# A change to a kernel

A Trainium2 kernel in Tile. Each change is traced through the code before it is run; then its result is given, and at the end why.

## The inputs

From the reference program:

~~~python
kernel_name = 'mk_xattn_seq_d2_seqx_r4_f3f353'
~~~

The reference program's inputs, by name, type and shape:

~~~text
x: float32 [8, 100, 512]
ctx_2048: float32 [8, 361, 512]
L0_xattn_w_q: float32 [512, 512]
L0_xattn_w_k: float32 [512, 512]
L0_xattn_w_v: float32 [512, 512]
L0_xattn_w_o: float32 [512, 512]
L0_xattn_alpha: float32 []
L1_xattn_ln1_scale: float32 [512]
L1_xattn_ln1_offset: float32 [512]
L1_xattn_wq1: float32 [512, 2048]
L1_xattn_bq1: float32 [2048]
L1_xattn_wk1: float32 [512, 2048]
L1_xattn_bk1: float32 [2048]
L1_xattn_wv1: float32 [512, 2048]
L1_xattn_bv1: float32 [2048]
L1_xattn_wo1: float32 [2048, 512]
L1_xattn_bo1: float32 [512]
L1_xattn_bias_k1: float32 [1, 1, 16, 128]
L1_xattn_bias_v1: float32 [1, 1, 16, 128]
L1_xattn_ln2_scale: float32 [512]
L1_xattn_ln2_offset: float32 [512]
L1_xattn_wq2: float32 [512, 2048]
L1_xattn_bq2: float32 [2048]
L1_xattn_wk2: float32 [512, 2048]
L1_xattn_bk2: float32 [2048]
L1_xattn_wv2: float32 [512, 2048]
L1_xattn_bv2: float32 [2048]
L1_xattn_wo2: float32 [2048, 512]
L1_xattn_bo2: float32 [512]
L1_xattn_bias_k2: float32 [1, 1, 16, 128]
L1_xattn_bias_v2: float32 [1, 1, 16, 128]
L1_xattn_ln_mlp_scale: float32 [512]
L1_xattn_ln_mlp_offset: float32 [512]
L1_xattn_w_fc1: float32 [512, 2048]
L1_xattn_b_fc1: float32 [2048]
L1_xattn_w_fc2: float32 [2048, 512]
L1_xattn_b_fc2: float32 [512]
~~~

## The kernel

This version passes the check below. Parts that the changes do not touch are left out, as marked.

~~~python
import math
from contextlib import ExitStack
import concourse.bass as bass
import concourse.tile as tile
from concourse import mybir
from concourse.masks import make_identity
from concourse._compat import with_exitstack
F32 = mybir.dt.float32
AF = mybir.ActivationFunctionType
ALU = mybir.AluOpType
AX = mybir.AxisListType
PSUM = bass.MemoryType.PSUM
DRAM = bass.MemoryType.DRAM
B, L, S, D = 8, 100, 361, 512
H, K, F = 16, 128, 2048
P = 128
DT = D // P
S1 = S + 1
TS = S - 2 * P
QB = 2
NQ = QB * L
R = H * L
NG = 3
HEADS = ((0, 6), (6, 12), (12, 16))
ROWS = ((0, 576), (576, 1088), (1088, 1600))
PAIRS = ((64, 320), (576, 832), (1088, 1344))
WHOLE = ((0, 5), (5, 10), (10, 16))
LONE = 64
GWIDTH = 576
KH = 181
B11, B21, B22, T1, T2, T3, T4 = range(7)
A11, A12, A22, A13, A23, A33, M1, M2, M3, M4 = range(10)
LN_EPS = 1e-5
W_SLOTS, V_SLOTS, C_SLOTS, P_SLOTS = 6, 2, 2, 3
TURN_BEHIND = 30
QD = 32
class Ring:
    def __init__(self, pool, shape, tag, slots, fill):
        self.pool, self.shape, self.tag, self.slots, self.fill = pool, shape, tag, slots, fill
        self.order, self.left, self.tiles, self.next = [], {}, {}, 0
    def plan(self, key):
        if key not in self.left:
            self.order.append(key)
            self.left[key] = 0
        self.left[key] += 1
    def issue(self):
        while self.next < len(self.order):
            if self.next >= self.slots and self.left[self.order[self.next - self.slots]]:
                return
            key = self.order[self.next]
            name = "_".join(map(str, key))
            self.tiles[key] = self.pool.tile(self.shape, F32, tag=self.tag, name=name)
            self.fill(key, self.tiles[key])
            self.next += 1
    def used(self, key):
        self.left[key] -= 1
        if not self.left[key]:
            del self.tiles[key]
@with_exitstack
def two_cross_attentions(ctx: ExitStack, tc: tile.TileContext, a: dict, out: bass.AP):
    nc = tc.nc
    const = ctx.enter_context(tc.tile_pool(name="const", bufs=1))
    wpool = ctx.enter_context(tc.tile_pool(name="w", bufs=W_SLOTS))
    vpool = ctx.enter_context(tc.tile_pool(name="v", bufs=V_SLOTS))
    cpool = ctx.enter_context(tc.tile_pool(name="c", bufs=C_SLOTS))
    work = ctx.enter_context(tc.tile_pool(name="work", bufs=2))
    small = ctx.enter_context(tc.tile_pool(name="small", bufs=6))
    dram = ctx.enter_context(tc.tile_pool(name="scratch", bufs=1, space=DRAM))
    ps_s = ps_t = ps_mm = ctx.enter_context(tc.tile_pool(name="ps", bufs=8, space=PSUM))
    def psum(pool, shape, name):
        return pool.tile(shape, F32, tag=pool.name, name=name)
    cTd = [dram.tile([P, 7 * 2 * KH], F32, tag=f"cTd{b}", name=f"cTd{b}") for b in range(B)]
    cxd = [dram.tile([P, 10 * P], F32, tag=f"cxd{b}", name=f"cxd{b}") for b in range(B)]
    xd = [dram.tile([L, D], F32, tag=f"xd{b}", name=f"xd{b}") for b in range(B)]
    wod = {}
    for l in range(2):
        for cp in range(2):
            wod[l, cp] = dram.tile([P, 4, 8, P], F32, tag=f"wod{l}_{cp}", name=f"wod{l}_{cp}")
    wkd = {}
    for l in range(2):
        for p in range(H // 2):
            wkd[l, p] = dram.tile([P, 2 * D], F32, tag=f"wkd{l}_{p}", name=f"wkd{l}_{p}")
    sbd, pbd = {}, {}
    for l in range(2):
        for b in range(B):
            sbd[l, b] = dram.tile([1, R], F32, tag=f"sbd{l}_{b}", name=f"sbd{l}_{b}")
            pbd[l, b] = dram.tile([1, R], F32, tag=f"pbd{l}_{b}", name=f"pbd{l}_{b}")
    def rows_of(ap):
        return ap.rearrange("(c p) n -> p c n", p=P)
    def fill_w(key, t):
        if key[0] != "wqe" or key[1]:
            load_w(nc.sync, key, t)
    def load_w(queue, key, t):
# ... lines 94 to 111 left out
        elif kind == "wo":
            l, _, cp, block = key[1:]
            if block[0] == "S":
                nc.sync.dma_start(out=t.rearrange("p (h n) -> p h n", h=8), in_=wod[l, cp][:, S_PLACE[block]])
                return
            c, half = cp + 2 * (block == "A22"), int(block[2]) - 1
            src = a[f"L1_xattn_wo{l + 1}"][half * 1024 : (half + 1) * 1024, c * P : (c + 1) * P]
            src = src.rearrange("(h p) n -> p h n", p=P)
        elif kind == "f1":
            src = rows_of(a["L1_xattn_w_fc1"][:, key[2] * 256 : (key[2] + 1) * 256])
        elif kind == "f2":
            c, half = key[2:]
            src = a["L1_xattn_w_fc2"][half * 1024 : (half + 1) * 1024, c * P : (c + 1) * P]
            src = src.rearrange("(h p) n -> p h n", p=P)
        else:
            return
        return queue.dma_start(out=t.rearrange("p (c n) -> p c n", c=src.shape[1]), in_=src)
    def fill_ctx0(key, t):
        src = a["ctx_2048"][key[2]]
        t = t[:, : 3 * D].rearrange("p (k n) -> p k n", k=3)
        nc.sync.dma_start(out=t[:, :2, :], in_=src[: 2 * P].rearrange("(c p) n -> p c n", p=P))
        nc.sync.dma_start(out=t[:TS, 2, :], in_=src[2 * P :])
    def fill_ctx(key, t):
        if key[1] < 0:
            return fill_ctx0(key, t)
        src = a["ctx_2048"][key[2]]
        t = t.rearrange("p (m u n) -> p m u n", m=2, n=P)
        nc.sync.dma_start(out=t[:, :, A11, :], in_=src[:P].rearrange("p (m n) -> p m n", m=2)[:, :, :P])
        nc.sync.dma_start(
            out=t[:, :, A12:A13, :], in_=src[P : 2 * P].rearrange("p (m u n) -> p m u n", m=2, n=P)
        )
        nc.sync.dma_start(
            out=t[:TS, :, A13:A33, :], in_=src[2 * P :].rearrange("p (m u n) -> p m u n", m=2, n=P)
        )
        d = cxd[key[2]].rearrange("p (m u n) -> p m u n", m=2, n=P)
        nc.sync.dma_start(out=t[:, :, M1:, :], in_=d[:, :, 1:, :])
        nc.sync.dma_start(out=t[:TS, :, A33, :], in_=d[:TS, :, 0, :])
    def fill_cT(key, t):
        if key[1] >= 0:
            nc.sync.dma_start(out=t.rearrange("p u c s -> p (u c s)"), in_=cTd[key[2]])
    rings = {
        "ctx": Ring(cpool, [P, 20 * P], "ctx", C_SLOTS, fill_ctx),
        "ctx0": Ring(work, [P, 9 * GWIDTH // 2], "pT", 2, fill_ctx0),
        "cT": Ring(cpool, [P, 7, 2, KH], "cT", C_SLOTS, fill_cT),
        "w": Ring(wpool, [P, 1024], "w", W_SLOTS, fill_w),
        "v": Ring(vpool, [P, 1024], "v", V_SLOTS, fill_w),
    }
    def w4(key):
        return rings["w"].tiles[key].rearrange("p (c n) -> p c n", c=DT)
    def w8(key):
        return rings["w"].tiles[key].rearrange("p (h n) -> p h n", h=8)
    def w2(key):
        return rings["w"].tiles[key].rearrange("p (h n) -> p h n", h=2)
    units = []
    def unit(fn, *keys):
        return fn, keys
    def emit():
        for _, keys in units:
            for ring, key in keys:
                rings[ring].plan(key)
        for ring in rings.values():
            ring.issue()
        for fn, keys in units:
            fn()
            for ring, key in keys:
                rings[ring].used(key)
                rings[ring].issue()
    Z = const.tile([P, DT, QB, R], F32, tag="Z", name="Z")
    zf = Z.rearrange("p c b r -> p (c b r)")
    def carve(i):
        return zf[:, i * 2048 : (i + 1) * 2048].rearrange("p (c n) -> p c n", c=DT)
    wq0, wk0, wqk, wv0, wo0, woT = (carve(i) for i in range(6))
    qT0 = zf[:, :3200].rearrange("p (c n) -> p c n", c=DT)
    wvo = carve(2)
    O = const.tile([P, 2, 2, 8, NQ], F32, tag="O", name="O")
    of = O.rearrange("p i j h t -> p (i j h t)")
    x0 = []
    for tag, n in (("y", 3), ("pb", 2), ("h", 1), ("h", 1), ("hT", 1)):
        bufs = {} if tag == "h" else {"bufs": 1}
        t = work.tile([P, n * D], F32, tag=tag, name=f"x_{len(x0)}", **bufs)
        x0 += [t[:L, i * D : (i + 1) * D] for i in range(n)]
    for c in range(DT):
        rows = slice(c * P, (c + 1) * P)
        nc.sync.dma_start(out=wq0[:, c, :], in_=a["L0_xattn_w_q"][rows])
        nc.scalar.dma_start(out=wk0[:, c, :], in_=a["L0_xattn_w_k"][rows])
    for b in range(B):
        (nc.sync, nc.scalar)[b % 2].dma_start(out=x0[b], in_=a["x"][b])
    ident = const.tile([P, P], F32, tag="ident", name="ident")
    make_identity(nc, ident)
    alpha = const.tile([P, 1], F32, tag="alpha", name="alpha")
    nc.gpsimd.dma_start(out=alpha, in_=a["L0_xattn_alpha"].partition_broadcast(P))
    VA = ("bq1", "bk1", "bias_k1", "bv1", "bias_v1", "b_fc1")
    VC = ("bq2", "bk2", "bias_k2", "bv2", "bias_v2")
    VB = ("ln1_scale", "ln1_offset", "ln2_scale", "ln2_offset", "ln_mlp_scale", "ln_mlp_offset")
    VB += ("bo1", "bo2", "b_fc2")
    def rows_tile(names, n, i):
        t = zf[: len(names) * n, 12288 + i * P : 12288 + (i + 1) * P]
        for i, v in enumerate(names):
            v = a["L1_xattn_" + v]
            v = v.rearrange("o t h k -> (o t h) k") if len(v.shape) == 4 else v.rearrange("(h k) -> h k", k=P)
            nc.gpsimd.dma_start(out=t[i * n : (i + 1) * n, :], in_=v)
        return t
    rows_a = rows_tile(VA, H, 0)
    rows_c = rows_tile(VC, H, 1)
    rows_b = rows_tile(VB, DT, 2)
    vecs = const.tile([P, len(VA) + len(VC), H], F32, tag="vecs", name="vecs")
    vec_b = const.tile([P, len(VB), DT], F32, tag="vec_b", name="vec_b")
    vec = {v: vecs[:, i, :] for i, v in enumerate(VA + VC)}
    dv = const.tile([P, 2, H], F32, tag="dv", name="dv")
    dq = const.tile([P, 2, H], F32, tag="dq", name="dq")
    ones = const.tile([P, 1], F32, tag="ones", name="ones")
    nc.gpsimd.memset(ones, 1.0)
    bqs = const.tile([P, 2, H], F32, tag="bqs", name="bqs")
    E = const.tile([P, 2, DT, H], F32, tag="E", name="E")
    e0 = const.tile([H, 2], F32, tag="e0", name="e0")
    half = const.tile([L, 1], F32, tag="half", name="half")
    nc.gpsimd.memset(half, -0.5)
    mv = const.tile([L, B, 2], F32, tag="mv", name="mv")
    rstd = const.tile([L, B], F32, tag="rstd", name="rstd")
    pp = [const.tile([P, 2, 3 * P], F32, tag=f"p{i}", name=f"p{i}") for i in range(P_SLOTS)]
    for t in pp:
        nc.gpsimd.memset(t[:, :, S:], 0.0)
    def vectors():
        for names, t, n, dst in (
            (VA, rows_a, H, vecs[:, : len(VA), :]),
            (VC, rows_c, H, vecs[:, len(VA) :, :]),
            (VB, rows_b, DT, vec_b),
        ):
            m = len(names) * n
            pv = psum(ps_mm, [P, m], "pv")
            nc.tensor.transpose(pv, t, ident[:m, :m])
            nc.vector.tensor_copy(dst.rearrange("p n h -> p (n h)"), pv)
        for l in range(2):
            n = l + 1
            nc.vector.tensor_scalar(bqs[:, l, :], vec[f"bq{n}"], 1.0 / math.sqrt(K), None, ALU.mult)
            nc.vector.tensor_tensor(dv[:, l, :], vec[f"bias_v{n}"], vec[f"bv{n}"], ALU.subtract)
            nc.vector.tensor_tensor(dq[:, l, :], vec[f"bias_k{n}"], vec[f"bk{n}"], ALU.subtract)
            nc.vector.tensor_tensor(dq[:, l, :], dq[:, l, :], vec[f"bq{n}"], ALU.mult)
            pe = psum(ps_mm, [H, 1], f"pe{l}")
            nc.tensor.matmul(pe, dq[:, l, :], ones, start=True, stop=True)
            nc.vector.tensor_scalar(e0[:, l : l + 1], pe, 1.0 / math.sqrt(K), None, ALU.mult)
    count = [0]
    evacs = [0]
    def evacuate(dst, src):
        evacs[0] += 1
        if evacs[0] % 2:
            nc.vector.tensor_copy(dst, src)
        else:
            nc.scalar.copy(dst, src)
    def bias_score(p, rows, nsb):
        nc.gpsimd.tensor_copy(p[:rows, S:S1], nsb)
    def exps(name, p, sc, rows, n, nsb):
        nm = small.tile([P, 1], F32, tag="nm", name=f"nm_{name}")
        den = small.tile([P, 1], F32, tag="den", name=f"den_{name}")
        nc.vector.tensor_scalar(
            p[:rows, :S], sc[:rows, :S], -1.0, nsb, ALU.mult, ALU.min, accum_out=nm[:rows]
        )
        nc.scalar.activation(
            p[:rows, :n], p[:rows, :n], AF.Exp, bias=nm[:rows], scale=-1.0, accum_out=den[:rows]
        )
        return den
    def normalise(name, p, den, rows, n):
        rden = small.tile([P, 1], F32, tag="rden", name=f"rden_{name}")
        nc.vector.reciprocal(rden[:rows], den[:rows])
        nc.scalar.mul(p[:rows, :n], p[:rows, :n], rden[:rows])
    def transposed(name, p, rows, dst):
        pt = psum(ps_t, [P, 3, P], f"ppt_{name}")
        for k in range(3):
            nc.tensor.transpose(pt[:, k, :rows], p[:rows, k * P : (k + 1) * P], ident[:rows, :rows])
        evacuate(dst, pt[:, :, :rows])
    def turned(p, dst, tiles, rows, quarter):
        keys = slice(quarter * QD, (quarter + 1) * QD)
        src = p[:, :tiles, :].rearrange("p m (k j b) -> p m k j b", k=3, b=QD)
        dst = dst.rearrange("p k (m i a) -> p m k i a", m=tiles, a=QD)
        with tc.high_priority(offset=-TURN_BEHIND):
            for i in range(rows // QD):
                nc.vector.transpose(dst[keys, :, :, i, :], src[i * QD : (i + 1) * QD, :, :, quarter, :])
    xs, loads = {}, [0]
    def load_rows(b, src=None, tag="h"):
        xs[b] = work.tile([L, D], F32, tag=tag, name=f"xr_{b}_{loads[0]}")
        loads[0] += 1
        nc.sync.dma_start(out=xs[b], in_=xd[b] if src is None else src)
    def keep_rows(b):
        st = small.tile([L, 6], F32, tag="stats", name=f"stats_{b}")
        nc.vector.bn_stats(st, xs[b])
        nc.sync.dma_start(out=xd[b], in_=xs.pop(b))
        nc.vector.bn_aggr(mv[:, b, :], st)
        var = small.tile([L, 1], F32, tag="var", name=f"var_{b}")
        nc.vector.tensor_scalar(var, mv[:, b, 1:2], LN_EPS, None, ALU.add)
        nc.gpsimd.tensor_tensor(rstd[:, b : b + 1], var, half, ALU.pow)
    xT = of[:, : DT * B * L].rearrange("p (c n) -> p c n", c=DT)
    q0s = xT[:, :2, :]
    def first():
        nc.scalar.dma_start(out=wv0, in_=rows_of(a["L0_xattn_w_v"]))
        nc.scalar.dma_start(out=wo0, in_=rows_of(a["L0_xattn_w_o"]))
        pqk = [psum(ps_mm if m < 3 else ps_s, [P, D], f"pqk_{m}") for m in range(DT)]
        for c in range(DT):
            for m in range(DT):
                nc.tensor.matmul(
                    pqk[m], wq0[:, c, m * P : (m + 1) * P], wk0[:, c, :], start=(c == 0), stop=(c == DT - 1)
                )
        for m in range(DT):
            nc.scalar.mul(wqk[:, m, :], pqk[m], 1.0 / math.sqrt(D))
        for c in range(DT):
            for hf in range(2):
                pt = psum(ps_t, [P, 4 * L], f"px_{c}_{hf}")
                for n in range(4):
                    nc.tensor.transpose(
                        pt[:, n * L : (n + 1) * L], x0[4 * hf + n][:, c * P : (c + 1) * P], ident[:L, :L]
                    )
                nc.vector.tensor_copy(xT[:, c, hf * 4 * L : (hf + 1) * 4 * L], pt)
# ... lines 323 to 345 left out
    def ctx0(b):
        t = rings["ctx0" if b % 2 else "ctx"].tiles["ctx", -1, b]
        return t[:, : 3 * D].rearrange("p (k n) -> p k n", k=3)
    def ctx_sums(b):
        cx = ctx0(b).rearrange("p k (m u n) -> p k m u n", m=2, n=P)
        t = work.tile([P, 2, 5, P], F32, tag="pb", name=f"msum_{b}", bufs=1)
        nc.gpsimd.tensor_tensor(t[:, :, 1], cx[:, 0, :, 1], cx[:, 1, :, 1], ALU.add)
        nc.gpsimd.tensor_tensor(t[:, :, 2], t[:, :, 1], cx[:, 0, :, 0], ALU.subtract)
        nc.gpsimd.tensor_tensor(t[:, :, 3], cx[:, 0, :, 1], cx[:, 0, :, 0], ALU.subtract)
        nc.gpsimd.tensor_tensor(t[:, :, 4], cx[:, 1, :, 0], t[:, :, 2], ALU.subtract)
        nc.gpsimd.tensor_tensor(t[:TS, :, 0], cx[:TS, 2, :, 0], cx[:TS, 2, :, 1], ALU.subtract)
        out = cxd[b].rearrange("p (m u n) -> p m u n", m=2, n=P)
        tc.keep_in_program_order(nc.sync.dma_start(out=out[:, :, 1:, :], in_=t[:, :, 1:, :]))
        nc.sync.dma_start(out=out[:TS, :, 0, :], in_=t[:TS, :, 0, :])
    def ctx_transposed(b):
        ct, cx = rings["cT"].tiles["cT", -1, b], ctx0(b)
# ... lines 362 to 376 left out
        nc.vector.tensor_tensor(ct[:, T4], ct[:, B21], ct[:, T2], ALU.subtract)
        nc.sync.dma_start(out=cTd[b], in_=ct.rearrange("p u c s -> p (u c s)"))
    def plain_scores(sc, ct, q1, q2, q12):
        rows = q1.shape[2]
        for off, blocks in ((0, ((q1, B11), (q2, B21))), (KH, ((q1, T3), (q12, B22)))):
            n = 0
            for q, blk in blocks:
                for c in range(2):
                    nc.tensor.matmul(
                        sc[:rows, off : off + KH], q[:, c, :], ct[:, blk, c, :], start=(n == 0), stop=(n == 3)
                    )
                    n += 1
    den0 = {}
    def l0_scores(b):
        ct = rings["cT"].tiles["cT", -1, b]
        sc = psum(ps_s, [P, 2 * KH], f"sc0_{b}")
        cols = slice(b * L, (b + 1) * L)
        plain_scores(sc, ct, qT0[:, :2, cols], qT0[:, 2:, cols], q0s[:, :, cols])
        p = pp[b // 2 % P_SLOTS][:, b % 2, :]
        den0[b] = p, exps(f"0_{b}", p, sc, L, S, None)
    pT0, xc0 = {}, {}
    def l0_normed(b):
        p, den = den0[b]
        normalise(f"0_{b}", p, den, L, S)
    def l0_probs(b):
        p, _ = den0.pop(b)
        load_rows(b, a["x"][b])
        pT0[b] = work.tile([P, 3, P], F32, tag="sums", name=f"pT0_{b}")
        transposed(f"0_{b}", p, L, pT0[b][:, :, :L])
    def l0_mixed(b):
        cx, pT = ctx0(b), pT0.pop(b)
        xc0[b] = work.tile([P, DT, L], F32, tag=("y", "hT")[b % 2], name=f"xc_{b}", bufs=1)
        ps = psum(ps_mm, [P, DT, L], f"pxc_{b}")
        for c in range(DT):
            for t in range(3):
                w = TS if t == 2 else P
                nc.tensor.matmul(
                    ps[:, c, :], cx[:w, t, c * P : (c + 1) * P], pT[:w, t, :L], start=(t == 0), stop=(t == 2)
                )
        nc.scalar.copy(xc0[b], ps)
    def l0_out(b):
        xc = xc0.pop(b)
        ps = psum(ps_mm, [L, D], f"pd0_{b}")
        for c in range(DT):
            nc.tensor.matmul(ps, xc[:, c, :], wvo[:, c, :], start=(c == 0), stop=(c == DT - 1))
        nc.vector.scalar_tensor_tensor(xs[b], ps, alpha[:L], xs[b], ALU.mult, ALU.add)
        keep_rows(b)
    def key0(kind, b):
        return "ctx0" if kind == "ctx" and b % 2 else kind, (kind, -1, b)
    def layer0_units():
        res = [unit(first)]
        def turned(b):
            return [unit(lambda: ctx_transposed(b), key0("ctx", b), key0("cT", b))] if b < B else []
        def scored(b):
            return [unit(lambda: l0_scores(b), key0("cT", b))] if b < B else []
        def normed0(b):
            return [unit(lambda: l0_normed(b))] if b < B else []
        def weights(p):
            return [unit(lambda: bias_weights(p), ("w", ("wqe", 0, p)))] if p < H // 2 else []
        def summed(p):
            key = "w", ("wqe", 0, p)
            return [unit(lambda: bias_sums(0, p, dk0[0][:, p * 2 * K : (p + 1) * 2 * K], True), key)]
        res += turned(0) + scored(0) + [unit(out_weight)] + normed0(0) + [unit(vectors)] + turned(1)
        res += weights(0) + weights(1) + weights(2) + weights(3)
        for b in range(B):
            res.append(unit(lambda b=b: l0_probs(b)))
            res += scored(b + 1)
            res.append(unit(lambda b=b: l0_mixed(b), key0("ctx", b)))
            res.append(unit(lambda b=b: ctx_sums(b), key0("ctx", b)))
            res += turned(b + 2) + normed0(b + 1)
            res += weights(b + 4)
            if b == 0:
                res.append(unit(bias_vectors))
            res.append(unit(lambda b=b: l0_out(b)))
            for p in ((), (0, 1), (2, 3), (4,), (5,), (6,), (7,), ())[b]:
                res += summed(p)
        return res
    hTs = {}
    def normed(n, q, c):
        if c == 0:
            if n < 2:
                hTs[n, q] = work.tile([P, DT, NQ], F32, tag="hT", name=f"hT_{n}_{q}", bufs=1)
            elif q % 2 == 0:
                t = cpool.tile([P, 7 * 2 * KH], F32, tag="cT", name=f"hT_{n}_{q}")
# ... lines 461 to 463 left out
                hTs["mlp", q // 2] = t
            for j in range(QB):
                b = q * QB + j
                h = hTs["rows", j] = xs.pop(b)
                nc.vector.tensor_scalar(h, h, mv[:, b, 0:1], rstd[:, b : b + 1], ALU.subtract, ALU.mult)
        pt = psum(ps_t, [P, NQ], f"ph_{n}_{q}_{c}")
        for j in range(QB):
            nc.tensor.transpose(
                pt[:, j * L : (j + 1) * L], hTs["rows", j][:, c * P : (c + 1) * P], ident[:L, :L]
# ... lines 473 to 476 left out
    def broadcast(queue, out, l, name, cols):
        v = a[f"L1_xattn_{name}{l + 1}"]
        v = v.rearrange("o t h k -> (o t h k)") if len(v.shape) == 4 else v
        return queue.dma_start(out=out, in_=v[cols].partition_broadcast(P))
    def bias_sums(l, p, dk, pinned):
        w = w4(("wqe", l, p))
        for c in range(DT):
            for h in range(2):
                wh = w[:, c, h * K : (h + 1) * K]
                ins = nc.vector.scalar_tensor_tensor(
                    wh, wh, 1.0 / math.sqrt(K), dk[:, h * K : (h + 1) * K], ALU.mult, ALU.mult,
                    accum_out=E[:, l, c, 2 * p + h : 2 * p + h + 1],
                )
                if pinned:
                    tc.keep_in_program_order(ins)
    def bias_keys(l, p):
        cols = slice(p * 2 * K, (p + 1) * 2 * K)
        dk = work.tile([P, 2, 2 * K], F32, tag="h", name=f"dk_{l}_{p}")
        broadcast(nc.sync, dk[:, 0, :], l, "bias_k", cols)
        broadcast(nc.sync, dk[:, 1, :], l, "bk", cols)
        nc.gpsimd.tensor_tensor(dk[:, 0, :], dk[:, 0, :], dk[:, 1, :], ALU.subtract)
        bias_sums(l, p, dk[:, 0, :], False)
    dk0 = [zf[:, i * 2048 : (i + 1) * 2048] for i in (3, 4)]
    def bias_vectors():
        for t, name in zip(dk0, ("bias_k", "bk")):
            tc.keep_in_program_order(broadcast(nc.gpsimd, t, 0, name, slice(0, H * K)))
        tc.keep_in_program_order(nc.vector.tensor_tensor(dk0[0], dk0[0], dk0[1], ALU.subtract))
    def bias_weights(p):
        tc.keep_in_program_order(load_w(nc.gpsimd, ("wqe", 0, p), rings["w"].tiles["wqe", 0, p]))
    nsbs = {}
    def bias_scores(l, q):
        hT = hTs[l, q]
# ... lines 509 to 511 left out
        sT = work.tile([H, NQ], F32, tag="sT", name=f"sT_{l}_{q}", bufs=1)
        nc.vector.tensor_scalar(sT, ps, e0[:, l : l + 1], -1.0, ALU.add, ALU.mult)
        nsb = work.tile([P, QB, 13], F32, tag="nsb", name=f"nsb_{l}_{q}")
# ... lines 515 to 524 left out
    def wk_transposed(l, p):
        raw, wkT = w4(("wkr", l, p)), w2(("wkT", l, 0, p))
        for j in range(2):
            pt = psum(ps_t, [P, D], f"pwk_{l}_{p}_{j}")
            for c in range(DT):
                nc.tensor.transpose(pt[:, c * P : (c + 1) * P], raw[:, c, j * K : (j + 1) * K], ident)
            evacuate(wkT[:, j, :], pt)
        nc.sync.dma_start(out=wkd[l, p], in_=rings["w"].tiles["wkT", l, 0, p])
    qs = {}
    def queries(l, q, h):
# ... lines 535 to 544 left out
        qs[h] = work.tile([P, NQ], F32, tag="q", name=f"q_{l}_{q}_{h}", bufs=3)
# ... lines 546 to 559 left out
    pTs, probs, sums = {}, {}, {}
    def lone_tile(l, q, j):
        p = pp[count[0] % P_SLOTS]
        count[0] += 1
        nsb = nsbs[l, q][:LONE, j, 0:1]
        bias_score(p[:, 0, :], LONE, nsb)
        both = work.tile([P, 2, LONE], F32, tag="sums", name=f"both_{l}_{q}_{j}")
        nc.gpsimd.tensor_tensor(both, Z[:, :2, j, :LONE], Z[:, 2:, j, :LONE], ALU.add)
        sc = psum(ps_s, [P, 2 * KH], f"sc_{l}_{q}_{j}")
        plain_scores(sc, rings["cT"].tiles["cT", l, q * QB + j], Z[:, :2, j, :LONE], Z[:, 2:, j, :LONE], both)
        den = exps(f"{l}_{q}_{j}", p[:, 0, :], sc, LONE, S1, nsb)
        probs[l, q, j, 0] = p, [den], LONE
    def pair_sums(l, q, j, r):
        a1, a2 = Z[:, :, j, r : r + P], Z[:, :, j, r + P : r + 2 * P]
        t = work.tile([P, 3, 2, P], F32, tag="sums", name=f"sums_{l}_{q}_{j}_{r}")
        nc.gpsimd.tensor_tensor(t[:, 0], a2[:, :2, :], a2[:, 2:, :], ALU.add)
        nc.gpsimd.tensor_tensor(t[:, 1], t[:, 0], a1[:, :2, :], ALU.subtract)
        nc.gpsimd.tensor_tensor(t[:, 2], a1[:, 2:, :], t[:, 1], ALU.subtract)
        nc.gpsimd.tensor_tensor(a2[:, :2, :], a2[:, :2, :], a1[:, :2, :], ALU.subtract)
        sums[l, q, j, r] = {
            "A11": a1[:, :2, :], "A12": a1[:, 2:, :], "A22": a2[:, 2:, :],
            "S1": t[:, 0], "S2": t[:, 1], "S3": a2[:, :2, :], "S4": t[:, 2],
        }
    state = {}
    def product(ps, a, blk, first):
        st = state["now"]
        for c in range(2):
            nc.tensor.matmul(
                ps[:, :KH],
                st["a"][a][:, c, :],
                st["ct"][:, blk, c, :],
                start=(first and c == 0),
                stop=(c == 1),
                skip_group_check=not first,
            )
# ... lines 595 to 632 left out
    def pair_exps(key, m):
        l, q, j, r = key
        p = state[key]["p"][m]
        nm = small.tile([P, 1], F32, tag="nm", name=f"nm_{l}_{q}_{j}_{r}_{m}")
        den = small.tile([P, 1], F32, tag="den", name=f"den_{l}_{q}_{j}_{r}_{m}")
        nc.vector.tensor_reduce(nm, p[:, :S1], AX.X, ALU.max, negate=True)
        nc.scalar.activation(p[:, :S1], p[:, :S1], AF.Exp, bias=nm, accum_out=den)
        probs[key][1].append(den)
    def rows_normed(l, q, j, r, m):
        p, dens, rows = probs[l, q, j, r]
        normalise(f"{l}_{q}_{j}_{r}_{m}", p[:, m, :], dens[m], rows, S1)
    def columns(l, q, g, j):
        r0, r1 = ROWS[g]
        if (l, q, g, j) not in pTs:
            t = work.tile([P, 9 * GWIDTH // 2], F32, tag="pT", name=f"pT_{l}_{q}_{g}_{j}")
            pTs[l, q, g, j] = t[:, : 9 * (r1 - r0) // 2].rearrange("p (u n) -> p u n", u=9)
        return pTs[l, q, g, j][:, :6, :].rearrange("p (k h) n -> p k (h n)", k=3)
    def column_sums(l, q, g, j, engine=nc.gpsimd):
        t, t3 = pTs[l, q, g, j], columns(l, q, g, j)
        nc.sync.dma_start(out=pbd[l, q * QB + j][:, slice(*ROWS[g])], in_=t3[TS : TS + 1, 2, :])
        engine.tensor_tensor(t[:, 6], t[:, 1], t[:, 0], ALU.subtract)
        engine.tensor_tensor(t[:, 1], t[:, 1], t[:, 3], ALU.subtract)
        engine.tensor_tensor(t[:, 7], t[:, 3], t[:, 6], ALU.subtract)
        engine.tensor_tensor(t[:, 8], t[:, 2], t[:, 7], ALU.subtract)
    def rows_turned(l, q, g, j, r, quarter):
        p, dens, rows = probs[l, q, j, r]
        n = rows * len(dens)
        c0 = r - ROWS[g][0]
        turned(p, columns(l, q, g, j)[:, :, c0 : c0 + n], len(dens), rows, quarter)
        if r + n == ROWS[g][1] and quarter == 3:
            column_sums(l, q, g, j)
    def last_turned(l, q, g, j, r, m):
        p, _, rows = probs[l, q, j, r]
        c0 = r - ROWS[g][0] + m * P
        transposed(f"{l}_{q}_{r}_{m}", p[:, m, :], rows, columns(l, q, g, j)[:, :, c0 : c0 + rows])
        if m:
            column_sums(l, q, g, j, nc.vector)
    mixes = {}
    def mixed(l, q, g, j, m, part):
        cx = rings["ctx"].tiles["ctx", l, q * QB + j].rearrange("p (m u n) -> p m u n", m=2, n=P)[:, m]
        pT = pTs[l, q, g, j]
        r0, r1 = ROWS[g]
        h = (r1 - r0) // 2
        c11, c12 = Z[:, 2 * m, j, r0 : r0 + h], Z[:, 2 * m, j, r0 + h : r1]
        c21, c22 = Z[:, 2 * m + 1, j, r0 : r0 + h], Z[:, 2 * m + 1, j, r0 + h : r1]
        def add(ps, blk, u, first=False, more=True, last=True, w=P):
            nc.tensor.matmul(
                ps, cx[:w, blk, :], pT[:w, u, :], start=first, stop=last, skip_group_check=more
            )
        name = f"{l}_{q}_{g}_{j}_{m}"
        if part == 0:
            x, z = psum(ps_mm, [P, h], f"mx_{name}"), psum(ps_mm, [P, h], f"mz_{name}")
            mixes[m] = x, z
            add(x, A11, 0, True, False)
            nc.scalar.copy(c11, x)
            add(z, M1, 6, True, False, False)
            add(z, A23, 5, more=False, w=TS)
            nc.scalar.copy(c22, z)
            return
        x, z = mixes[m]
        if part == 1:
            add(x, M2, 7)
            nc.scalar.copy(c12, x)
            add(z, M4, 3, last=False)
            add(z, A33, 5, w=TS)
            nc.vector.tensor_tensor(c12, z, c12, ALU.add)
        elif part == 2:
            add(x, M3, 1)
            y = psum(ps_mm, [P, h], f"my_{name}")
            add(y, A12, 2, True, False, False)
            add(y, A13, 4, more=False, w=TS)
            nc.vector.tensor_tensor(c22, x, c22, ALU.add)
            nc.vector.tensor_tensor(c11, y, c11, ALU.add)
        else:
            add(x, A22, 8, last=False)
            add(x, A23, 4, w=TS)
            nc.scalar.copy(c21, x)
    pbs = {}
    def bias_probs(l, q, g):
        h0, h1 = WHOLE[g]
        t = work.tile([P, QB, 600], F32, tag="pb", name=f"pb_{l}_{q}_{g}", bufs=1)
        for j in range(QB):
            src = pbd[l, q * QB + j].rearrange("o r -> (o r)")[h0 * L : h1 * L]
            nc.sync.dma_start(out=t[:, j, : (h1 - h0) * L], in_=src.partition_broadcast(P))
        pbs[l, q] = t, h0
    def head_out(l, q, h):
        w = rings["v"].tiles["wv", l, q, h // 2].rearrange("p (c n) -> p c n", c=DT)
        t, h0 = pbs[l, q]
        add = t[:, :, (h - h0) * L : (h - h0 + 1) * L]
        nc.gpsimd.tensor_scalar(add, add, dv[:, l, h : h + 1], 1.0, ALU.mult, ALU.mult)
        ps = psum(ps_mm, [P, NQ], f"po_{l}_{q}_{h}")
        for c in range(DT):
            nc.tensor.matmul(
                ps,
                w[:, c, (h % 2) * K : (h % 2 + 1) * K],
                Z[:, c, :, h * L : (h + 1) * L],
                start=(c == 0),
                stop=(c == DT - 1),
            )
        nc.vector.scalar_tensor_tensor(
            O[:, h // 8, q % 2, h % 8, :].rearrange("p (b t) -> p b t", b=QB),
            ps.rearrange("p (b t) -> p b t", b=QB),
            vec[f"bv{l + 1}"][:, h : h + 1],
            add,
            ALU.add,
            ALU.add,
        )
    OB = {(i, j): O[:, i, j] for i in range(2) for j in range(2)}
    ys, mm = {}, {}
    def weight_sums(l, cp, ch):
        w = rings["w"].tiles["wor", l, cp, ch].rearrange("p (u n) -> p u n", u=4)
        a11, a12, a21, a22 = (w[:, u] for u in range(4))
        nc.gpsimd.tensor_tensor(a22, a21, a22, ALU.add)
        nc.gpsimd.tensor_tensor(a21, a21, a11, ALU.subtract)
        nc.gpsimd.tensor_tensor(a11, a22, a11, ALU.subtract)
        nc.gpsimd.tensor_tensor(a12, a12, a11, ALU.subtract)
        nc.sync.dma_start(
            out=wod[l, cp][:, :, 2 * ch : 2 * ch + 2, :], in_=w.rearrange("p u (h n) -> p u h n", h=2)
        )
    def out_sums(stage):
        if stage == 0:
            nc.vector.tensor_tensor(OB[0, 0], OB[0, 1], OB[0, 0], ALU.subtract)
            nc.vector.tensor_tensor(OB[1, 0], OB[1, 0], OB[1, 1], ALU.subtract)
            nc.gpsimd.tensor_tensor(OB[0, 1], OB[0, 1], OB[1, 1], ALU.subtract)
            nc.gpsimd.tensor_tensor(OB[1, 0], OB[1, 0], OB[0, 0], ALU.add)
        else:
            nc.vector.tensor_tensor(OB[1, 1], OB[1, 1], OB[0, 0], ALU.subtract)
    S_PLACE = {"S1": 3, "S2": 0, "S3": 2, "S4": 1}
    PRODUCTS = {
        "P1": ("A11", 0, 0), "P2": ("A12", 1, 0), "P3": ("S4", 1, 1), "P5": ("S1", 0, 0),
        "P6": ("S2", 1, 1), "P7": ("S3", 0, 1), "P4": ("A22", 1, 0),
    }
    def attn_out(l, hf, cp, name):
        if (l, hf) not in ys:
            ys[l, hf] = work.tile([P, DT, 2 * NQ], F32, tag="y", name=f"y_{l}_{hf}", bufs=1)
# ... lines 768 to 771 left out
        more = name in ("P7", "P4")
        if not more:
            mm["wo", cp] = psum(ps_mm, [P, NQ], f"pwo_{l}_{hf}_{cp}_{name}")
        ps = mm["wo", cp]
        for h in range(8):
            nc.tensor.matmul(
                ps, w[:, h, :], OB[i, j][:, h, :], start=(h == 0 and not more), stop=(h == 7), skip_group_check=more
            )
        def plus(dst, bias, src):
            nc.vector.scalar_tensor_tensor(dst, ps, bias, src, ALU.add, ALU.add)
        if name == "P1":
            nc.scalar.copy(c21, ps)
# ... lines 784 to 797 left out
    def back(y, off, b, then, chunks=range(DT)):
        if b not in pbacks:
            pbacks[b] = psum(ps_t, [L, D], f"pb_{b}")
        ps = pbacks[b]
        for c in chunks:
            nc.tensor.transpose(ps[:, c * P : (c + 1) * P], y[:, c, off : off + L], ident)
        if DT - 1 not in chunks:
            return
        del pbacks[b]
        nc.vector.tensor_tensor(xs[b], ps, xs[b], ALU.add)
        then(b)
    gs, ts, ws = {}, {}, {}
    def right_sums(engine, b11, b12, b21, b22, t1, t2, t4):
        engine.tensor_tensor(t1, b12, b11, ALU.subtract)
        engine.tensor_tensor(t2, b22, t1, ALU.subtract)
        engine.tensor_tensor(b12, b12, b22, ALU.subtract)
        engine.tensor_tensor(t4, b21, t2, ALU.subtract)
    def left_sums(engine, a11, a12, a21, a22, s1, s2, s4):
        engine.tensor_tensor(s1, a21, a22, ALU.add)
        engine.tensor_tensor(s2, s1, a11, ALU.subtract)
        engine.tensor_tensor(s4, a12, s2, ALU.subtract)
        engine.tensor_tensor(a21, a21, a11, ALU.subtract)
    def blocks_of(t, n):
        return [t[:, i * n : (i + 1) * n, j * NQ : (j + 1) * NQ] for i in range(2) for j in range(2)]
    def hidden_in(hf):
        h = blocks_of(hTs["mlp", hf], 2)
        t = work.tile([P, 3, 2, NQ], F32, tag="pb", name=f"ht_{hf}", bufs=1)
        right_sums(nc.vector, *h, t[:, 0], t[:, 1], t[:, 2])
        ts["h", hf] = dict(zip(("B11", "T3", "B21", "B22", "T1", "T2", "T4"), h + [t[:, i] for i in range(3)]))
        g0, g1 = (of[:, i * 3200 : (i + 1) * 3200].rearrange("p (f t) -> p f t", f=8) for i in range(2))
        t = zf[:, 6400:11200].rearrange("p (u f t) -> p u f t", u=3, f=8)
        g = [x[:, :, j * NQ : (j + 1) * NQ] for x in (g0, g1) for j in range(2)]
        gs[hf] = g
        ts["g", hf] = dict(zip(("B11", "T3", "B21", "B22", "T1", "T2", "T4"), g + [t[:, i] for i in range(3)]))
    def hidden_sums(hf, k):
        w1, w2 = w4(("f1", hf, k)), w4(("f1", hf, 4 + k))
        t = work.tile([P, 3, 2, 256], F32, tag="pT", name=f"fs_{hf}_{k}")
        blocks = [w1[:, :2], w1[:, 2:], w2[:, :2], w2[:, 2:]]
        left_sums(nc.gpsimd, *blocks, t[:, 0], t[:, 1], t[:, 2])
        ws["h", hf, k] = dict(zip(("A11", "A12", "S3", "A22", "S1", "S2", "S4"), blocks + [t[:, i] for i in range(3)]))
    def hidden(hf, k, part):
        a, b = ws["h", hf, k], ts["h", hf]
        c11, c12, c21, c22 = (g[:, 2 * k : 2 * k + 2, :] for g in gs[hf])
        key = "h", hf, k
        def add(name, sa, sb, first=False):
            if first:
                mm[key, name] = psum(ps_mm, [P, 2, NQ], f"p{name}_{hf}_{k}")
            ps = mm[key, name]
            for f in range(2):
                for c in range(2):
                    nc.tensor.matmul(
                        ps[:, f, :], a[sa][:, c, f * P : (f + 1) * P], b[sb][:, c, :],
                        start=first and f == c == 0, stop=f == c == 1, skip_group_check=True,
                    )
            return ps
        def gelu(dst, src, block):
            for f in range(2):
                i = block * 8 + 2 * k + f
                nc.scalar.activation(dst[:, f, :], src[:, f, :], AF.Gelu, bias=vec["b_fc1"][:, i : i + 1])
# ... lines 857 to 872 left out
    def mlp_sums(hf, c):
        blocks = [w8(("f2", hf, cc, half)) for cc in (c, c + 2) for half in range(2)]
        t = cpool.tile([P, 20 * P], F32, tag="ctx", name=f"fs1_{hf}_{c}")
        t = t[:, :2048].rearrange("p (u f n) -> p u f n", u=2, f=8)
        s4 = work.tile([P, 8, P], F32, tag="pT", name=f"fs4_{hf}_{c}")
        left_sums(nc.vector, *blocks, t[:, 0], t[:, 1], s4)
        ws["o", hf, c] = dict(zip(("A11", "A12", "S3", "A22", "S1", "S2", "S4"), blocks + [t[:, 0], t[:, 1], s4]))
    def mlp_out(hf, c, part, between=lambda: None):
        if (c, part) == (0, 0):
            n = DT * 2 * NQ
# ... lines 883 to 885 left out
        key = "o", hf, c
        def add(name, sa, sb, first=False):
            if first:
                mm[key, name] = psum(ps_mm, [P, NQ], f"p{name}_{hf}_{c}")
            ps = mm[key, name]
            for f in range(8):
                nc.tensor.matmul(
                    ps, a[sa][:, f, :], b[sb][:, f, :],
                    start=first and f == 0, stop=f == 7, skip_group_check=True,
                )
                if f == 3:
                    between()
            return ps
        def biased(dst, ps, cc):
            nc.scalar.activation(dst, ps, AF.Identity, bias=vec_b[:, 8, cc : cc + 1])
# ... lines 901 to 909 left out
        else:
            biased(c21, add("fx", "A22", "T4"), c + 2)
    def store(b):
        nc.sync.dma_start(out=out[b], in_=xs.pop(b))
    W = "w"
    steps = [(l, q, g) for l in range(2) for q in range(B // QB) for g in range(NG)]
    def e_units(l):
        return [unit(lambda p=p: bias_keys(l, p), (W, ("wqe", l, p))) for p in range(H // 2)]
    def project_units(n):
        l, q, g = steps[n]
        res = []
        if g == 0:
            res += [unit(lambda c=c: normed(l, q, c)) for c in range(DT)]
            res.append(unit(lambda: bias_scores(l, q)))
        later = None
        h0, h1 = HEADS[g]
        ready = next(h for h in range(H) if (h + 1) * L >= PAIRS[g][0] + 2 * P)
        for h in range(h0, h1):
            if q == 0 and h % 2 == 0:
                if later:
                    res += later
                    later = None
                key = "wkT", l, 0, h // 2
                res.append(unit(lambda p=h // 2: wk_transposed(l, p), (W, ("wkr", l, h // 2)), (W, key)))
            res.append(unit(lambda h=h: queries(l, q, h), (W, ("wq", l, q, h // 2))))
            if later:
                res += later
            later = [unit(lambda h=h: wide_queries(l, q, h), (W, ("wkT", l, q, h // 2)))]
            if h == ready:
                later.append(unit(lambda: pair_sums(l, q, 0, PAIRS[g][0])))
        return res + later
    def mix_units(n, j):
        l, q, g = steps[n]
        return [
            unit(lambda m=m, part=part: mixed(l, q, g, j, m, part), ("ctx", ("ctx", l, q * QB + j)))
            for m in range(2)
            for part in range(4)
        ]
    def out_units(n):
        l, q, g = steps[n]
        res = [unit(lambda h=h: head_out(l, q, h), ("v", ("wv", l, q, h // 2))) for h in range(*WHOLE[g])]
        return [unit(lambda: bias_probs(l, q, g))] + res
    def rows_unit(q, tag="h"):
        return unit(lambda: [load_rows(q * QB + j, tag=tag) for j in range(QB)])
    def sums_units(l):
        return [
            unit(lambda cp=cp, ch=ch: weight_sums(l, cp, ch), (W, ("wor", l, cp, ch)))
            for cp in range(2)
            for ch in range(4)
        ]
    def product_units(l, hf, *names):
        return [
            unit(lambda cp=cp, name=name: attn_out(l, hf, cp, name), (W, ("wo", l, hf, cp, PRODUCTS[name][0])))
            for name in names
            for cp in range(2)
        ]
    def close_units(l, hf):
        res = [unit(lambda: out_sums(0))]
        res += product_units(l, hf, "P3") + [unit(lambda: out_sums(1))] + product_units(l, hf, "P5", "P6", "P7")
        fetch = [unit(lambda b=b: load_rows(b)) for b in range(hf * 4, hf * 4 + 4)]
        last = [
            unit(lambda j=j: back(ys[l, hf], j * L, hf * 4 + j, keep_rows)) for j in range(4)
        ]
        return res + fetch[:2] + product_units(l, hf, "P4") + last[:1] + fetch[2:3] + last[1:2] + fetch[3:] + last[2:]
    def mlp_units(hf):
        norm = []
        for q in (2 * hf, 2 * hf + 1):
            norm.append(rows_unit(q, "sums"))
            norm += [unit(lambda q=q, c=c: normed(2, q, c)) for c in range(DT)]
        hid, mlp = [unit(lambda: hidden_in(hf))], []
        for k in range(4):
            keys = [(W, ("f1", hf, k)), (W, ("f1", hf, 4 + k))]
            sums = unit(lambda k=k: hidden_sums(hf, k), *keys)
            hid.insert(len(hid) - 2 if k else 0, sums)
            hid += [unit(lambda k=k, part=part: hidden(hf, k, part), *keys) for part in range(4)]
        for c in range(2):
            a11, a12, a21, a22 = ((W, ("f2", hf, cc, half)) for cc in (c, c + 2) for half in range(2))
            mlp.insert(len(mlp) - 1 if c else 0, unit(lambda c=c: mlp_sums(hf, c), a11, a12, a21, a22))
            for part, keys in enumerate(((a11, a12), (), (a21,), (a22,))):
                mlp.append(unit(lambda c=c, part=part: mlp_out(hf, c, part), *keys))
        def ends(j, chunks=range(DT)):
            return unit(lambda: back(ys["mlp", hf], j * L, hf * 4 + j, store, chunks))
        def fetch(*js):
            return unit(lambda: [load_rows(hf * 4 + j) for j in js])
        end = [fetch(2, 3), ends(2), ends(3), fetch(0, 1)]
        end += [ends(j, cs) for cs in (range(3), range(3, 4)) for j in range(2)]
        return norm, hid, mlp, end
    def woven(x, y):
        if not x:
            return y
        res, k = [], 0
        for n, u in enumerate(x):
            res.append(u)
            upto = (n + 1) * len(y) // len(x)
            res += y[k:upto]
            k = upto
        return res
    def score_units(n, j):
        l, q, g = steps[n]
        key = "cT", ("cT", l, q * QB + j)
        pairs = [PAIRS[g][0], PAIRS[g][0] + 2 * P]
        res = []
        def end(r):
            res = [unit(lambda m=m: rows_normed(l, q, j, r, m)) for m in range(2 if r else 1)]
            if n == len(steps) - 1 and j and r == pairs[1]:
                return res + [unit(lambda m=m: last_turned(l, q, g, j, r, m)) for m in range(2)]
            return res + [unit(lambda x=x: rows_turned(l, q, g, j, r, x)) for x in range(4)]
        late = []
        if g == 0:
            res.append([unit(lambda: lone_tile(l, q, j), key)])
            late = end(0)
        for m, r in enumerate(pairs):
            after = [r + 2 * P] if m == 0 else [pairs[0]] if j == 0 else []
            for part in range(4):
                u = [unit(lambda r=r, part=part: pair_part(l, q, j, r, part), key)]
                if part < 3:
                    n = (len(late) + 2 - part) // (3 - part)
                    u, late = late[:n] + u, late[n:]
                if part == 1:
                    jj = j if m == 0 else j + 1
                    u += [unit(lambda x=x, jj=jj: pair_sums(l, q, jj, x)) for x in after]
                res.append(u)
            late = end(r)
            res[-1], late = late[:1] + res[-1], late[1:]
        res.append(late)
        return res
    units += layer0_units()
    units.append(rows_unit(0))
    units += project_units(0)
    for n, (l, q, g) in enumerate(steps):
        ahead = project_units(n + 1) if n + 1 < len(steps) else []
        half_ahead = (len(ahead) + 1) // 2
        for j in range(QB):
            fill = []
            k = 2 * g + j
            if q % 2 == 0 and (l or q):
                closing = close_units(*((l, q // 2 - 1) if q else (l - 1, 1)))
                fill += {2: closing[:9], 3: closing[9:]}.get(k, [])
            elif q % 2:
                fill += {0: product_units(l, q // 2, "P1"), 2: product_units(l, q // 2, "P2")}.get(k, [])
            mix = mix_units(n, 0) if j else mix_units(n - 1, 1) if n else []
            part = ahead[:half_ahead] if j == 0 else ahead[half_ahead:]
            outs = []
            if n == len(steps) - 1:
                outs = held[:6] if j == 0 else held[6:9]
            elif j and n:
                outs = out_units(n - 1)
                if n == len(steps) - 2:
                    held, outs = outs + out_units(n), []
            part = woven(part, outs) if len(part) > len(outs) else woven(outs, part)
            if mix:
                lead = (len(part) + 2) // 3 if ahead else len(part) - 2 + j
                fill += part[:lead]
                part = part[lead:]
                fill += woven(part, mix) if len(part) > len(mix) else woven(mix, part)
            else:
                fill += part
            if l == 0 and q == 2:
                fill += e_units(1)[4 * k // 3 : 4 * (k + 1) // 3]
            if l == 0 and q % 2:
                fill += sums_units(q // 2)[4 * k // 3 : 4 * (k + 1) // 3]
            if g == 1 and j and n < len(steps) - 2:
                fill.append(rows_unit((q + 1) % 4))
            groups = score_units(n, j)
            k = 0
            for i, us in enumerate(groups):
                units += us
                upto = (i + 1) * len(fill) // len(groups)
                units += fill[k:upto]
                k = upto
    n = len(steps) - 1
    drain = mix_units(n, 1) + out_units(n) + close_units(1, 1)
    norm, hid, mlp, end = mlp_units(0)
    norm1, hid1, mlp1, end1 = mlp_units(1)
    units += held[9:] + norm[:5] + woven(drain, norm[5:])
    def whole():
        for fn, _ in end1[1:4]:
            fn()
    mlp1[-1] = unit(lambda: mlp_out(1, 1, 3, whole), *mlp1[-1][1])
    units += hid + woven(mlp, norm1) + woven(hid1, end) + mlp1[:-1] + end1[:1] + mlp1[-1:] + end1[4:]
    emit()
_OUT = ((B, L, D), "float32")
def kernel(**inputs):
    import numpy as _np
    import concourse.bacc as _bacc
    from concourse.bass_utils import run_bass_kernel_spmd as _run
    nc = _bacc.Bacc("TRN2", target_bir_lowering=False, num_devices=1)
    arrays, args = {}, {}
    for name, value in inputs.items():
        v = _np.ascontiguousarray(value)
        arrays[f"in_{name}_dram"] = v
        args[name] = nc.dram_tensor(
# ... lines 1102 to 1104 left out
    out = nc.dram_tensor("out_0_dram", shape, mybir.dt.from_np(_np.dtype(dtype)), kind="ExternalOutput").ap()
    with tile.TileContext(nc) as tc:
        two_cross_attentions(tc, args, out)
    r = _run(nc, [arrays], core_ids=[0])
    return r.results[0]["out_0_dram"]
~~~

## The check

Each version is built for the chip and then run in the instruction-level simulator with its race detector on. The run must end, and the outputs must be finite and agree with the reference within bounds. A version can fail by a data race, a semaphore race, a deadlock, NaN or inf, wrong values, a read of memory that it has not written, or a refusal by the build. The simulator fills memory that was never written with NaN and refuses most reads of bytes that still belong to an earlier tile. Tile gives a tile its slot at its first write; tiles of one tag take their slots in the order in which the code first writes them, while other ready work may be reordered; a deadlock over slots is found when the kernel is built.

## Change 1, to the kernel above

~~~diff
--- before.py
+++ after.py
@@ -186,10 +186,11 @@
     O = const.tile([P, 2, 2, 8, NQ], F32, tag="O", name="O")
     of = O.rearrange("p i j h t -> p (i j h t)")
     x0 = []
-    for tag, n in (("y", 3), ("pb", 2), ("h", 1), ("h", 1), ("hT", 1)):
-        bufs = {} if tag == "h" else {"bufs": 1}
-        t = work.tile([P, n * D], F32, tag=tag, name=f"x_{len(x0)}", **bufs)
-        x0 += [t[:L, i * D : (i + 1) * D] for i in range(n)]
+    for b in range(B):
+        if b < QB:
+            x0.append(work.tile([L, D], F32, tag="h", name=f"x_{b}"))
+        else:
+            x0.append(of[:L, 3200 + (b - QB) * D : 3200 + (b - QB + 1) * D])
     for c in range(DT):
         rows = slice(c * P, (c + 1) * P)
         nc.sync.dma_start(out=wq0[:, c, :], in_=a["L0_xattn_w_q"][rows])
@@ -286,15 +287,17 @@
         with tc.high_priority(offset=-TURN_BEHIND):
             for i in range(rows // QD):
                 nc.vector.transpose(dst[keys, :, :, i, :], src[i * QD : (i + 1) * QD, :, :, quarter, :])
-    xs, loads = {}, [0]
-    def load_rows(b, src=None, tag="h"):
+    xs, loads = dict(enumerate(x0)), [0]
+    def load_rows(b, tag="h"):
         xs[b] = work.tile([L, D], F32, tag=tag, name=f"xr_{b}_{loads[0]}")
         loads[0] += 1
-        nc.sync.dma_start(out=xs[b], in_=xd[b] if src is None else src)
-    def keep_rows(b):
+        nc.sync.dma_start(out=xs[b], in_=xd[b])
+    def keep_rows(b, keep=False):
         st = small.tile([L, 6], F32, tag="stats", name=f"stats_{b}")
         nc.vector.bn_stats(st, xs[b])
-        nc.sync.dma_start(out=xd[b], in_=xs.pop(b))
+        nc.sync.dma_start(out=xd[b], in_=xs[b])
+        if not keep:
+            del xs[b]
         nc.vector.bn_aggr(mv[:, b, :], st)
         var = small.tile([L, 1], F32, tag="var", name=f"var_{b}")
         nc.vector.tensor_scalar(var, mv[:, b, 1:2], LN_EPS, None, ALU.add)
@@ -400,7 +403,6 @@
         normalise(f"0_{b}", p, den, L, S)
     def l0_probs(b):
         p, _ = den0.pop(b)
-        load_rows(b, a["x"][b])
         pT0[b] = work.tile([P, 3, P], F32, tag="sums", name=f"pT0_{b}")
         transposed(f"0_{b}", p, L, pT0[b][:, :, :L])
     def l0_mixed(b):
@@ -420,7 +422,7 @@
         for c in range(DT):
             nc.tensor.matmul(ps, xc[:, c, :], wvo[:, c, :], start=(c == 0), stop=(c == DT - 1))
         nc.vector.scalar_tensor_tensor(xs[b], ps, alpha[:L], xs[b], ALU.mult, ALU.add)
-        keep_rows(b)
+        keep_rows(b, b < QB)
     def key0(kind, b):
         return "ctx0" if kind == "ctx" and b % 2 else kind, (kind, -1, b)
     def layer0_units():
@@ -742,10 +744,11 @@
     def weight_sums(l, cp, ch):
         w = rings["w"].tiles["wor", l, cp, ch].rearrange("p (u n) -> p u n", u=4)
         a11, a12, a21, a22 = (w[:, u] for u in range(4))
-        nc.gpsimd.tensor_tensor(a22, a21, a22, ALU.add)
-        nc.gpsimd.tensor_tensor(a21, a21, a11, ALU.subtract)
-        nc.gpsimd.tensor_tensor(a11, a22, a11, ALU.subtract)
-        nc.gpsimd.tensor_tensor(a12, a12, a11, ALU.subtract)
+        with tc.high_priority(offset=-TURN_BEHIND):
+            nc.gpsimd.tensor_tensor(a22, a21, a22, ALU.add)
+            nc.gpsimd.tensor_tensor(a21, a21, a11, ALU.subtract)
+            nc.gpsimd.tensor_tensor(a11, a22, a11, ALU.subtract)
+            nc.gpsimd.tensor_tensor(a12, a12, a11, ALU.subtract)
         nc.sync.dma_start(
             out=wod[l, cp][:, :, 2 * ch : 2 * ch + 2, :], in_=w.rearrange("p u (h n) -> p u h n", h=2)
         )
@@ -990,7 +993,7 @@
         def ends(j, chunks=range(DT)):
             return unit(lambda: back(ys["mlp", hf], j * L, hf * 4 + j, store, chunks))
         def fetch(*js):
-            return unit(lambda: [load_rows(hf * 4 + j) for j in js])
+            return unit(lambda: [load_rows(hf * 4 + j, "h" if j < 2 else "sums") for j in js])
         end = [fetch(2, 3), ends(2), ends(3), fetch(0, 1)]
         end += [ends(j, cs) for cs in (range(3), range(3, 4)) for j in range(2)]
         return norm, hid, mlp, end
@@ -1034,7 +1037,6 @@
         res.append(late)
         return res
     units += layer0_units()
-    units.append(rows_unit(0))
     units += project_units(0)
     for n, (l, q, g) in enumerate(steps):
         ahead = project_units(n + 1) if n + 1 < len(steps) else []
@@ -1067,7 +1069,7 @@
             if l == 0 and q == 2:
                 fill += e_units(1)[4 * k // 3 : 4 * (k + 1) // 3]
             if l == 0 and q % 2:
-                fill += sums_units(q // 2)[4 * k // 3 : 4 * (k + 1) // 3]
+                fill = woven(fill, sums_units(q // 2)[4 * k // 3 : 4 * (k + 1) // 3])
             if g == 1 and j and n < len(steps) - 2:
                 fill.append(rows_unit((q + 1) % 4))
             groups = score_units(n, j)
~~~

### Trace

1. The hunks in order.
   - `x0` loses its `y`/`pb`/`h`/`hT` tiles. Rows 0 and 1 become two `h` tiles, and rows 2 to 7 become slices of `of`.
   - `xs` starts as `dict(enumerate(x0))`, `load_rows` loses `src`, and `keep_rows` gains `keep`.
   - `l0_probs` no longer reloads x.
   - `l0_out` passes `b < QB`.
   - `weight_sums` puts its four gpsimd operations under `tc.high_priority(offset=-TURN_BEHIND)`.
   - The MLP `fetch` uses tag `sums` for j of 2 and 3.
   - `rows_unit(0)` goes.
   - `sums_units` are woven into `fill` rather than appended.

2. Do the new slices fit in O and miss its other tenant?
   - O has 2*2*8*200 = 6400 columns.
   - b=2 takes 3200..3712, b=4 takes 4224..4736, and b=7 takes 5760..6272.
   - `xT = of[:, : DT * B * L]` is 4*8*100 = 3200 columns, 0..3200, and `q0s` lies inside it.
   - The ranges are disjoint and in bounds. Parts of `first` and `out_weight` are left out, so any use of `of` there cannot be read. The printed aliases `qT0`, `wvo` and the six carves are all in `zf`.

3. Are all rows written before they are read?
   - The loop `nc.sync ... dma_start(out=x0[b], in_=a["x"][b])` still fills all eight.
   - Each destination is [100, 512], matching a["x"][b].
   - `first` transposes `x0[4 * hf + n][:, c * P : (c + 1) * P]` with `ident[:L, :L]`, reading 100 partitions only, so the unwritten partitions 100 to 127 stay unread.

4. Does x survive until its residual use? The only printed write to x0 is now
   `nc.vector.scalar_tensor_tensor(xs[b], ps, alpha[:L], xs[b], ALU.mult, ALU.add)`.
   - It comes after the transposes, and Tile orders the overwrite behind those reads.
   - For b=0, `xs[0]` is the `h` tile holding x. For b=5, it is `of` columns 4736..5248. For b=7, it is the last slice. Each equals what `load_rows(b, a["x"][b])` used to fetch.
   - The operand is legal for VectorE: one PSUM input, one SBUF input at partition 0, and a per-partition scalar.

5. Could a head result land in O while a row there is still needed? `head_out` first appears through `out_units(n - 1)` at step n=1, after all of `layer0_units` in the traced order. Its writes overlap earlier reads of the same O tile, so Tile adds the waits. The bn_stats read and the store `nc.sync.dma_start(out=xd[b], in_=xs[b])` are accesses of that tile too.

6. The `h` tag has two slots, since `work` has bufs=2. Rows 0 and 1 hold both until `normed(0, 0, 3)`. Does anything in layer 0 request a third?
   - The reload that did so is deleted.
   - `bias_keys` uses `h`, but only `e_units(1)` calls it, at l=0, q=2.
   - `bias_vectors` uses `zf`.
   - The next printed `h` request is `rows_unit(1)` at q=0, g=1, j=1, traced after `normed(0, 0, ...)`, whose last reads free the slots. No cycle over slots appears.

7. With `rows_unit(0)` gone, who supplies `h = hTs["rows", j] = xs.pop(b)` for q=0?
   - `keep_rows(0, True)` and `keep_rows(1, True)` leave the entries in `xs`; b=2 onward are deleted.
   - The kept values are the residual results just stored to xd[0] and xd[1].
   - `normed` overwrites them in place, but only behind the store's read, which Tile tracks; a later `load_rows(0)` in `close_units(0, 0)` gets the unnormalised rows.
   - For q=1, `rows_unit(1)` reloads rows 2 and 3 from xd. This closes with the same data under the same names.

8. The tags that lost x0: `y`, `pb` and `hT` keep their later tiles. Their sizes come from `ys` (1600), `msum` (1280) and `hT` (800), all larger than the removed ones per tag (1536, 1024, 512). No slot shrinks under a reader. The `h` width stays 512.

9. MLP `fetch` with `sums` (two slots, at least 768 columns, so 512 fit).
   - For hf=0, `end` is woven with `hid1`, which follows `woven(mlp, norm1)`. The `norm1` loads of rows 4 to 7 under `sums` are all popped and transposed by then.
   - `fetch(2, 3)` takes both slots; `ends(2)` and `ends(3)` store and free them; `fetch(0, 1)` uses `h`.
   - For hf=1, `end1[:1]` again takes both `sums` slots, after `end` is complete. `whole` runs `end1[1:4]`: two stores, then rows 4 and 5 in `h`, whose former rows 0 and 1 were stored at the close of `end`.
   - No unit between needs a third `sums` tile: `hidden_sums` uses `pT`, `mlp_sums` uses `ctx` and `pT`.

10. Weaving and the `w` ring: could a unit reach a key that has not been issued, which would be a KeyError at build?
    - `issue` stalls when the key six places back has uses left.
    - In an odd q the open keys are `wq` and `wkT` pairs. `wkT` for heads 0 and 1 lives over wide 0, queries 2, wide 1, so one new `wq` key falls inside.
    - Sums per fill, from `4 * k // 3`, are 1,1,2,1,1,2 for k=0..5, so about two or three new keys enter such a life, even across the j=0/j=1 cut. The two P1 or P2 keys stand at the start of a j=0 fill, and they cannot split an `ahead` list.
    - Five foreign keys would be needed to stall, which is not reached. `wor` keys have one use each.
    - For an empty fill, `woven` returns y, so no unit is lost; otherwise the last `upto` is len(y).

11. Are `wod` blocks written before their reads? `sums_units(0)` runs over q=1, and the first reads of its S blocks come in `close_units(0, 0)` at q=2, k=2. P1 and P2 read A11 and A12 from the input. Ring lookahead is at most six keys, and the project keys of q=2, k=0 and 1 lie between. `sums_units(1)` at q=3 precedes layer 1.

12. Lowered priority in `weight_sums`: the four operations are an in-place chain a22, a21, a11, a12, and the store reads `w`. Priority moves them among ready work but keeps tracked dependencies; the store waits for all four. The slot is merely held longer, and nothing the chain waits on needs that slot.

13. Weighing: the riskiest new access is the residual of rows 2 to 7 inside O. It is closed by columns starting at 3200, where xT ends, and by O's first `head_out` coming after `l0_out(7)`. The next is the two held `h` slots, closed by removal of the reload. What remains is unseen use of `of` in the left-out parts. The forecast is that the version passes.

Verdict before the run: it passes the check (chance of passing: 86 in 100).

### Result

The version passed the check.

## Why change 1 passed

A near version produced NaN or inf:

~~~text
NonfiniteError: xd0_94 has 51200 nan elements, 100%
~~~

From that version to this one:

~~~diff
--- before.py
+++ after.py
@@ -293,9 +293,10 @@
         loads[0] += 1
         nc.sync.dma_start(out=xs[b], in_=xd[b])
-    def keep_rows(b, store=True):
+    def keep_rows(b, keep=False):
         st = small.tile([L, 6], F32, tag="stats", name=f"stats_{b}")
         nc.vector.bn_stats(st, xs[b])
-        if store:
-            nc.sync.dma_start(out=xd[b], in_=xs.pop(b))
+        nc.sync.dma_start(out=xd[b], in_=xs[b])
+        if not keep:
+            del xs[b]
         nc.vector.bn_aggr(mv[:, b, :], st)
         var = small.tile([L, 1], F32, tag="var", name=f"var_{b}")
@@ -422,5 +423,5 @@
             nc.tensor.matmul(ps, xc[:, c, :], wvo[:, c, :], start=(c == 0), stop=(c == DT - 1))
         nc.vector.scalar_tensor_tensor(xs[b], ps, alpha[:L], xs[b], ALU.mult, ALU.add)
-        keep_rows(b, b >= QB)
+        keep_rows(b, b < QB)
     def key0(kind, b):
         return "ctx0" if kind == "ctx" and b % 2 else kind, (kind, -1, b)
~~~

The rows 0 and 1 now have two consumers. `normed` takes the tiles left in `xs` and normalises them in place, and `close_units(0, 0)` later calls `load_rows(b)` for b of 0 to 3, which reads `xd[b]` for the residual. The riskiest point is therefore whether `xd[0]` and `xd[1]` are still written once the tiles are kept.

The line that keeps it right is `nc.sync.dma_start(out=xd[b], in_=xs[b])`, now unconditional; `keep` governs only `del xs[b]`. Tile orders the in-place overwrite in `normed` behind this store's read.

The near version passed `b >= QB` as `store`, so b of 0 and 1 kept their tiles but skipped the store. Scratch `xd0` and `xd1` stayed unwritten. The simulator fills unwritten memory with NaN, and the message names `xd0_94` with 51200 NaN elements, 100%, which is exactly 100 × 512: the whole tile. The reader is likely the first `load_rows(0)` in `close_units(0, 0)`; the message names only the tile. The deciding rule, that memory must be written before it is read, comes from the check's description and the message.

In the kernel before change 1, `keep_rows` stored every row unconditionally, which protected the same reload.

The trace in hindsight. Step 7 decided it: it noted that the kept values are "just stored to xd[0] and xd[1]" and that a later `load_rows(0)` needs them, which is exactly what the near version lacked.

Step 4 is false in "The only printed write to x0 is now" the residual: besides the initial load, `nc.vector.tensor_scalar(h, h, mv[:, b, 0:1], ...)` in `normed` writes rows 0 and 1 in place, as step 7 says itself.

Step 10's "about two or three new keys" is an estimate. Its account of the open keys also misses l=0, q=3, g=2, where `ahead` is `project_units` for l=1, q=0: there `wkr` keys join, and `wkT` is opened by `wk_transposed` and closed before the next pair. Step 2 left use of `of` in the unseen lines open; the pass settles that doubt for the simulator, along with the ring and slot doubts of steps 6, 9 and 10. No chip run is shown.

To carry over. When a change keeps a tile in SBUF to skip a reload, find every later reload of its scratch copy, and check that the store feeding them still runs for the kept indices.
